# Four-layer graph attention network over a batch of graphs

A Trainium2 kernel in Tile, and a series of changes to it. Each change is traced through the code, then its result is given.

`fast_path` computes four attention layers per graph, and `kernel_body` runs `general_path` afterwards only if the flag `wrong` reads 1. Work is written as Python generators that yield an engine and a ready time; the main loop picks the next step from the estimates in `Plan` and issues its instructions, so these estimates fix the order in which the code writes its tiles. SP and POOL bring in features, weights and edges, PE projects and gathers, ACT copies PSUM results, and DVE multiplies masks into numerators. Tiles come from tagged pools with few slots, such as `pp0` and `pp1` with one each, `hT` with three and `edge0` and `edge1` with one each. Data dependences and slot releases between the issued instructions are turned into waits by the framework.

## The inputs

The reference program's inputs, by name, type and shape:

~~~text
x: float32 [16, 1024, 256]
adj: int32 [16, 1024, 1024]
L0_gnn_W: float32 [256, 256]
L0_gnn_a: float32 [4, 128]
L1_gnn_W: float32 [256, 256]
L1_gnn_a_src: float32 [4, 64]
L1_gnn_a_dst: float32 [4, 64]
L2_gnn_W: float32 [4, 256, 64]
L2_gnn_a_src: float32 [4, 5, 64]
L2_gnn_a_dst: float32 [4, 5, 64]
L2_gnn_bias: float32 [4, 64]
L2_gnn_ln_gamma: float32 [4, 64]
L2_gnn_ln_beta: float32 [4, 64]
L3_gnn_W: float32 [256, 256]
L3_gnn_a: float32 [1, 512]
~~~

## The kernel

This version passes the check below. Parts that the changes do not touch are left out, as marked.

~~~python
import math
from contextlib import ExitStack
import concourse.bass as bass
import concourse.tile as tile
from concourse import mybir
from concourse.masks import make_identity
from concourse._compat import with_exitstack
F32 = mybir.dt.float32
BF16 = mybir.dt.bfloat16
I32 = mybir.dt.int32
I16 = mybir.dt.int16
FP8 = mybir.dt.float8e4
U8 = mybir.dt.uint8
U16 = mybir.dt.uint16
AF = mybir.ActivationFunctionType
ALU = mybir.AluOpType
AX = mybir.AxisListType
P = 128
MASKED = -(2.0**100)
LOWEST = -3.0e38
@with_exitstack
def general_path(
# ... lines 23 to 40 left out
):
    nc = tc.nc
    B, N, F = x.shape
    H, T, HO = a_src_2.shape
    NB = N // P
    KC = F // P
    HALF = 512
    NH = N // HALF
    SLOPE = (0.2, 0.2, 0.01, 0.2)
    HEADS = (H, H, H, 1)
    NSRC = (H, H, T * H, 1)
    VW = F + T * H
    const = ctx.enter_context(tc.tile_pool(name="const", bufs=1))
    state = ctx.enter_context(tc.tile_pool(name="state", bufs=1))
    work = ctx.enter_context(tc.tile_pool(name="work", bufs=3))
    small = ctx.enter_context(tc.tile_pool(name="small", bufs=4))
    ps_t = ctx.enter_context(tc.tile_pool(name="ps_t", bufs=2, space=bass.MemoryType.PSUM))
    ps_o = ctx.enter_context(tc.tile_pool(name="ps_o", bufs=2, space=bass.MemoryType.PSUM))
    ps_m = ctx.enter_context(tc.tile_pool(name="ps_m", bufs=2, space=bass.MemoryType.PSUM))
    ident = const.tile([P, P], F32, name="ident")
    make_identity(nc, ident)
    neg_half = const.tile([P, H], F32, name="neg_half")
    nc.vector.memset(neg_half, -0.5)
    half_off = const.tile([P, 1], F32, name="half_off")
    nc.vector.memset(half_off, -0.5)
    zeros = const.tile([P, H], F32, name="zeros")
    nc.vector.memset(zeros, 0.0)
    def rows(src: bass.AP, offset: int, dims: list, name: str, pool, **kw):
        t = pool.tile([P] + [n for _, n in dims], F32, name=name, **kw)
        nc.sync.dma_start(t, bass.AP(tensor=src.tensor, offset=src.offset + offset, ap=[[0, P]] + dims))
        return t
    wa, wd = [], []
    for layer in range(4):
        wa.append(const.tile([P, KC, F + NSRC[layer]], F32, name=f"wa{layer}"))
        wd.append(const.tile([P, KC, NSRC[layer]], F32, name=f"wd{layer}"))
# ... lines 76 to 82 left out
    with tc.tile_pool(name="prep", bufs=3) as prep:
        w3_in = prep.tile([P, KC, F], F32, name="w3_in")
        nc.sync.dma_start(w3_in, w_3.rearrange("(c p) f -> p c f", p=P))
        for k in range(KC):
            pw = ps_m.tile([P, HALF], F32, name="pm")
# ... lines 88 to 90 left out
        def fold(layer: int, row: bass.AP, to: bass.AP, n: int, k: int):
            prod = prep.tile([P, F], F32, name="prod")
            nc.vector.tensor_mul(prod, wa[layer][:, k, :F], row)
            nc.vector.tensor_reduce(to, prod.rearrange("p (h d) -> p h d", h=n), AX.X, ALU.add)
# ... lines 95 to 110 left out
    x_in = state.tile([P, NB, F], F32, name="x_in")
    adj_c = state.tile([P, NB, N], I16, name="adj_c")
    off01 = state.tile([P, NB], F32, name="off01")
    neg_m = state.tile([P, NB, N], BF16, name="neg_m")
    x_cur = state.tile([P, NB, F], F32, name="x_cur")
    hT = state.tile([P, KC, N], F32, name="hT")
    v_all = [state.tile([P, NB, VW], F32, name=f"v{i}") for i in range(2)]
    att = state.tile([P, NB, F], F32, name="att")
    def load_x(b):
        nc.sync.dma_start(x_in, x[bass.ds(b, 1)].rearrange("o (c p) f -> p (o c) f", p=P))
    def load_adj(b):
        for nb in range(NB):
            raw = work.tile([P, N], I32, name="raw", bufs=2)
            nc.sync.dma_start(raw, adj[bass.ds(b, 1), nb * P : (nb + 1) * P, :].rearrange("o p n -> p (o n)"))
            nc.vector.tensor_scalar(adj_c[:, nb, :], raw, float(T + 1), -1.0, ALU.min, ALU.max)
            far = work.tile([P, N], BF16, name="far", bufs=1)
            nc.scalar.activation(far, adj_c[:, nb, :], AF.Square, bias=half_off, accum_out=off01[:, nb : nb + 1])
    def mask(nb: int, op):
        nc.vector.tensor_scalar(neg_m[:, nb, :], adj_c[:, nb, :], 0.0, MASKED, op, ALU.mult)
    def prepare(layer: int, nb: int, xt: bass.AP):
        cols = slice(nb * P, (nb + 1) * P)
        st = small.tile([P, nc.vector.BN_STATS_DIM], F32, name="st")
        nc.vector.bn_stats(st, xt)
        mv = small.tile([P, nc.vector.BN_AGGR_DIM], F32, name="mv")
        nc.vector.bn_aggr(mv, st)
        rs = small.tile([P, 2], F32, name="rs")
        nc.vector.tensor_scalar_add(rs[:, 0:1], mv[:, 1:2], 1e-5)
        nc.gpsimd.tensor_tensor(rs[:, 1:2], rs[:, 0:1], neg_half[:, 0:1], ALU.pow)
        hn = work.tile([P, F], F32, name="hn")
        nc.vector.tensor_scalar(hn, xt, mv[:, 0:1], rs[:, 1:2], ALU.subtract, ALU.mult)
        ph = ps_m.tile([P, HALF], F32, name="pm")
        for k in range(KC):
            nc.tensor.transpose(ph[:, k * P : (k + 1) * P], hn[:, k * P : (k + 1) * P], ident)
        nc.scalar.activation(hT[:, :, cols], ph[:, :F].rearrange("p (k n) -> p k n", k=KC), AF.Relu)
        width = F + NSRC[layer]
        pv = ps_m.tile([P, HALF], F32, name="pm")
        for k in range(KC):
            nc.tensor.matmul(pv[:, :width], hT[:, k, cols], wa[layer][:, k, :], start=(k == 0), stop=(k == KC - 1))
        nc.scalar.copy(v_all[layer % 2][:, nb, :width], pv[:, :width])
    def over_rows(layer: int, col: int, to: bass.AP):
        for s in range(NH):
            pb = ps_m.tile([P, HALF], F32, name="pm")
            for k in range(KC):
                nc.tensor.matmul(
                    pb,
                    wd[layer][:, k, col : col + 1].to_broadcast([P, P]),
                    hT[:, k, s * HALF : (s + 1) * HALF],
                    start=(k == 0),
                    stop=(k == KC - 1),
                )
            nc.scalar.copy(to[:, s * HALF : (s + 1) * HALF], pb)
    def attend(layer: int, logits: list, mx: bass.AP, src, po: bass.AP, heads: list, sums: bass.AP):
# ... lines 163 to 166 left out
        c = small.tile([P, 4, H], F32, name="c")
# ... lines 168 to 172 left out
        for i, h in enumerate(heads):
            t = logits[i]
            low = work.tile([P, N], F32, name="low")
# ... lines 176 to 178 left out
            pt = ps_t.tile([P, NB, P], F32, name="pt")
            for j in range(NB):
                nc.tensor.transpose(pt[:, j, :], low[:, j * P : (j + 1) * P], ident)
            eT = work.tile([P, NB, P], F32, name="eT", bufs=2)
# ... lines 183 to 186 left out
    def attention(layer: int, pool, finish):
        heads = list(range(HEADS[layer]))
        n = len(heads)
        dst = pool.tile([P, n, N], F32, name="dst")
        for h in heads:
            over_rows(layer, h, dst[:, h, :])
        for nb in range(NB):
            mx = small.tile([P, H], F32, name="mx")
            logits = []
            for h in heads:
                t = work.tile([P, N], F32, name="t", bufs=5)
# ... lines 198 to 201 left out
            po = ps_o.tile([P, HALF], F32, name="po")
            sums = small.tile([P, H], F32, name="sums")
            attend(layer, logits, mx[:, :n], v_all[layer % 2][:, nb, F : F + n], po, heads, sums)
            inv = small.tile([P, H], F32, name="inv")
# ... lines 206 to 212 left out
    def attention_by_type(pool, finish):
        v = v_all[0]
        for h in range(H):
            dst = pool.tile([P, T, N], F32, name="dst_t")
            for t in range(T):
                over_rows(2, t * H + h, dst[:, t, :])
            for nb in range(NB):
                col = lambda t: v[:, nb, F + t * H + h : F + t * H + h + 1]
                is_t = pool.tile([P, T, N], U16, name="is_t")
                for t in range(T):
                    nc.vector.tensor_scalar(is_t[:, t, :], adj_c[:, nb, :], float(t + 1), None, ALU.is_equal)
                w = pool.tile([P, N], F32, name="w")
                nc.vector.scalar_tensor_tensor(w, dst[:, 0, :], col(0), is_t[:, 0, :], ALU.add, ALU.mult)
                for t in range(1, T):
                    z = pool.tile([P, N], F32, name="z", bufs=2)
                    nc.scalar.activation(z, dst[:, t, :], AF.Identity, bias=col(t))
                    nc.vector.copy_predicated(w, is_t[:, t, :], z)
                mx = small.tile([P, H], F32, name="mx")
                lt = work.tile([P, N], F32, name="t", bufs=5)
# ... lines 232 to 234 left out
                po = ps_o.tile([P, HALF], F32, name="po")
                sums = small.tile([P, H], F32, name="sums")
                attend(2, [lt], mx[:, 0:1], None, po, [h], sums)
                inv = small.tile([P, H], F32, name="inv")
# ... lines 239 to 243 left out
    def finish_0(nb: int):
        nc.gpsimd.tensor_add(x_cur[:, nb, :], att[:, nb, :], x_in[:, nb, :])
        prepare(1, nb, x_cur[:, nb, :])
    def finish_1(nb: int):
        nc.gpsimd.tensor_add(x_cur[:, nb, :], att[:, nb, :], x_cur[:, nb, :])
        prepare(2, nb, x_cur[:, nb, :])
    def finish_2(nb: int):
        by_head = lambda ap: ap.rearrange("p (h d) -> p h d", h=H)
        wide = lambda ap: ap.unsqueeze(2).to_broadcast([P, H, HO])
        o = work.tile([P, F], F32, name="o")
        nc.gpsimd.tensor_add(o, att[:, nb, :], bias_r)
        nc.vector.scalar_tensor_tensor(o, o, 0.0, v_all[0][:, nb, :F], ALU.max, ALU.add)
        s = small.tile([P, 4, H], F32, name="s")
# ... lines 257 to 259 left out
        sq = work.tile([P, F], F32, name="sq")
# ... lines 261 to 269 left out
    def graph(b, nxt):
        worst = small.tile([P, 1], F32, name="worst")
        nc.vector.tensor_reduce(worst, off01, AX.X, ALU.max)
        pf = ps_m.tile([P, HALF], F32, name="pm")
        nc.tensor.transpose(pf[0:1, :P], worst, ident)
        far_max = small.tile([1, 1], F32, name="far_max")
        nc.vector.tensor_reduce(far_max, pf[0:1, :P], AX.X, ALU.max)
        typed = small.tile([1, 1], I32, name="typed")
# ... lines 278 to 283 left out
        with tc.tile_pool(name="l0", bufs=1) as pool:
# ... lines 285 to 287 left out
        with tc.tile_pool(name="l1", bufs=1) as pool:
            attention(1, pool, finish_1)
        with tc.If(has_types > 0) as cmp:
            with tc.tile_pool(name="l2t", bufs=1) as pool:
                attention_by_type(pool, finish_2)
        with cmp.Else():
            with tc.tile_pool(name="l2", bufs=1) as pool:
                attention(2, pool, finish_2)
        for nb in range(NB):
            mask(nb, ALU.is_le)
        if nxt is not None:
            load_adj(nxt)
        def finish_3(nb: int):
            y = work.tile([P, F], F32, name="y")
            nc.gpsimd.tensor_add(y, att[:, nb, :], x_cur[:, nb, :])
            nc.sync.dma_start(out[bass.ds(b, 1), nb * P : (nb + 1) * P, :].rearrange("o p f -> p (o f)"), y)
        with tc.tile_pool(name="l3", bufs=1) as pool:
# ... lines 305 to 310 left out
LEAST = 2.0**-40
LIVE = 4
BANKS = 2
TILES = 12
LATE_TILES = 5
LATE = 32
LATE_SUMS = 20
SLACK = 50
FETCH = 15000.0
APART = 5000.0
X_APART = 2000.0
LANDS = 8000.0
BY_DVE = 2
ROW_LEAD = 3
STAGGER = 4
V_ONES = 2
STORE = 2000.0
HOLD = 100
DIRECT = 3
FOLD = 15000.0
DELAY = 12000.0
EARLY = 100
EARLY_EDGES = 110
LOADED = 8
ROWS = 1
ATTS = 3
YS = 2
MANY = 4
PACE = 0.0
AHEAD = 52
TURNS = 2
PAIRS = 3
JOINED = 2
HN_LATE = 400.0
NEAR = 80.0
M_PE = 250.0
M_ACT = 0.0
M_DVE = 250.0
MARGIN = {"PE": M_PE, "ACT": M_ACT, "DVE": M_DVE}
PE_LATE = 210.0
ACT_LATE = 160.0
DVE_LATE = 150.0
POOL_LATE = 100.0
ORDER = (
# ... lines 355 to 361 left out
LATER = 30
LAST = 0
SPREAD = 0
SOONER = 300.0
AT_ONCE = -(10**6)
ACT_STATS = (0,)
SETTLE = 83.0
SECOND = 4000.0
APART_1 = 2000.0
BLOCK = 5000.0
LOOK = 25000.0
WARM = 36
WARM_MAX = 4
WARM_TOP = 4
WARM_ROW = 5
BY_ACT = 2
DIRECT_HEADS = 2
WARM_FOLD = 20
LARGE = ("v_", "x_cur", "mask", "sums", "near", "greatest", "p0", "p1", "p2", "p3", "p4", "p5", "p6", "p7", "p8", "p9", "r_", "po", "pl", "pp", "row", "hT", "raw", "inv")
class Plan:
    def __init__(self):
        self.free = dict.fromkeys(("PE", "ACT", "DVE", "POOL", "SP"), 0.0)
        self.now = 0.0
        self.mode = None
        self.last = None
        self.made = {}
    def spend(self, engine: str, busy: float, more: float = 0.0, reads=(), writes=()):
        start = self.free[engine] if engine == self.last else max(self.free[engine], self.now)
        start = max(start, *(self.made.get(name, 0.0) for name in reads), 0.0)
        self.last = engine
        self.free[engine] = start + busy
        self.now = start + busy + more
        for name in writes:
            self.made[name] = self.now
    def cost(self, engine: str, op: str, a: tuple, k: dict):
        size = lambda ap: math.prod(ap.shape[1:])
        aps = [v for v in (*a, *k.values()) if hasattr(v, "shape")]
        n = max(size(v) for v in aps)
        if engine == "PE":
            out, left = a[0], a[1]
            wide = size(left) > 64
# ... lines 403 to 409 left out
        if op == "dma_start":
            total = math.prod(a[0].shape) * mybir.dt.size(a[0].dtype)
            return (600.0 if engine == "POOL" else 400.0), 2200.0 + total / 180.0
        given = sum(size(v) == 1 for v in aps)
        if engine == "ACT":
            if "accum_out" in k:
                return 328.0 + 0.833 * n + 92.0 * (given - 1), ACT_LATE + 30.0
            if n == 1024:
                return 1000.0, ACT_LATE
# ... lines 419 to 441 left out
            def __getattr__(self, op):
                call = getattr(eng, op)
                def timed(*a, **k):
                    r = call(*a, **k)
                    aps = [v.tensor.name for v in (*a, *k.values()) if hasattr(v, "shape")]
                    own = [n for n in aps if not n.startswith(LARGE)]
                    plan.spend(name, *plan.cost(name, op, a, k), own[aps[0] in own :], own[: aps[0] in own])
                    return r
                return timed
        return Timed()
@with_exitstack
def kernel_body(ctx: ExitStack, tc: tile.TileContext, *args: bass.AP):
    nc = tc.nc
    keep = ctx.enter_context(tc.tile_pool(name="keep", bufs=1))
    wrong = keep.tile([1, 1], I32, name="wrong")
    fast_path(tc, keep, wrong, *args)
    again = nc.values_load(wrong[0:1, 0:1], min_val=0, max_val=1)
    with tc.If(again > 0):
        general_path(tc, *args)
# ... lines 461 to 482 left out
):
# ... lines 484 to 496 left out
    G, N, F = x.shape
    H, T, HO = a_src_2.shape
    NB = N // P
    KC = F // P
    QUAD = 4
    NQ2 = NB // 2
    SLOPE = (0.2, 0.2, 0.01, 0.2)
    HEADS = (H, H, H, 1)
    LAYERS = len(HEADS)
    WIDTH = [F // n + 2 for n in HEADS]
    VW = max(n * w for n, w in zip(HEADS, WIDTH))
    MAXN = max(HEADS)
    const = ctx.enter_context(tc.tile_pool(name="const", bufs=1))
    ident = const.tile([P, P], F32, name="ident")
    make_identity(nc, ident)
    neg_half = const.tile([P, NB], F32, name="neg_half")
    nc.vector.memset(neg_half, -0.5)
    ones = const.tile([P, P // 2], F32, name="ones")
    nc.vector.memset(ones, 1.0)
    wide_of = [const.tile([P, 2 * P // 2 + 4 * MAXN], F32, name=f"wide{k}") for k in range(3)]
# ... lines 517 to 519 left out
    greatest = const.tile([P, G * LAYERS], F32, name="greatest")
    sums = const.tile([P, G * NB], F32, name="sums")
    def rows(src: bass.AP, offset: int, dims: list):
        return bass.AP(tensor=src.tensor, offset=src.offset + offset, ap=[[0, P]] + dims)
    wa = [const.tile([P, KC, HEADS[i], WIDTH[i]], F32, name=f"wa{i}") for i in range(LAYERS)]
    bias_r, gamma_r, beta_r = (const.tile([P, F], F32, name=n) for n in ("bias_r", "gamma_r", "beta_r"))
    graphs = ctx.enter_context(tc.tile_pool(name="graphs", bufs=LIVE))
    units = ctx.enter_context(tc.tile_pool(name="units", bufs=3))
    probs = ctx.enter_context(tc.tile_pool(name="probs", bufs=1))
    work = ctx.enter_context(tc.tile_pool(name="work", bufs=2))
    small = ctx.enter_context(tc.tile_pool(name="small", bufs=4))
    dram = ctx.enter_context(tc.tile_pool(name="dram", bufs=3, space=bass.MemoryType.DRAM))
    ps_r = ctx.enter_context(tc.tile_pool(name="ps_r", bufs=1, space=bass.MemoryType.PSUM))
    ps_o = ctx.enter_context(tc.tile_pool(name="ps_o", bufs=2, space=bass.MemoryType.PSUM))
    ps_p = ctx.enter_context(tc.tile_pool(name="ps_p", bufs=1, space=bass.MemoryType.PSUM))
    scratch = ps_o.tile([P, 512], F32, name="po")
    def keep_warm(count: int):
        for _ in range(count):
            nc.tensor.transpose(scratch[:, :P], ident, ident)
# ... lines 539 to 545 left out
    def free_banks():
        if not spare and at_tile[0] == len(tiles) and not covered and opened and all(opened):
            spare.append(0)
            banks.extend(opened[-2:])
        mine = [k for k in range(BANKS) if banks[k] is not None]
        if spare and banks[BANKS + spare[0] % 2] is not None:
            mine.append(BANKS + spare[0] % 2)
        return mine
    def free_bank():
        mine = free_banks()
        return max(1.0, min(banks[k] for k in mine)) if mine else False
    def bank():
        k = min(free_banks(), key=lambda k: banks[k])
        banks[k] = None
        if k >= BANKS:
            spare[0] += 1
            return ps_o.tile([P, 512], F32, name="po"), k
        return ps_p.tile([P, 512], F32, name=f"pp{k}"), k
    def drop(k: int):
        banks[k] = plan.now
    def free_for(u: "Unit"):
        return free_bank() or (u is main[0] and free_wide())
    def bank_for(u: "Unit"):
        if free_bank() and (u is not main[0] or not free_wide() or free_bank() <= free_wide()):
            t, k = bank()
            return t, lambda: drop(k)
        t, k = wide_bank()
        return t[:, :512], lambda: leave_wide(k)
    wide_free = [0.0, 0.0]
    def free_wide():
        return max(1.0, min((t for t in wide_free if t is not None), default=0.0)) if any(t is not None for t in wide_free) else False
    def wide_bank(dt=F32):
        k = wide_free.index(min(t for t in wide_free if t is not None))
        wide_free[k] = None
        return ps_r.tile([P, 4096 // mybir.dt.size(dt)], dt, name=f"r{k}"), k
    def leave_wide(k: int):
        wide_free[k] = plan.now
    folded = {}
    def weights(layer: int):
        own = layers[0][0]
        yield "SP", lambda: own.g.x is not None and (
            layer == 0 or (layer < 2 or layer - 2 in folded) and own.row and len(own.row) > DIRECT_HEADS and own.row[DIRECT_HEADS][1] + DELAY * (layer - 1) + 1.0
        )
        p, slot = numerators()
        n = HEADS[layer]
        w = F // n
        given, turned_w = (p[:, i * KC * F : (i + 1) * KC * F].rearrange("p (c f) -> p c f", c=KC) for i in range(2))
        edge = small.tile([P, 32], F32, name=f"edge{layer % 2}", bufs=1)
        dve.memset(edge, 0.0)
        if n == 1:
            turned_w = given
        if layer == 2:
            for k in range(KC):
                sp.dma_start(
                    given[:, k].rearrange("p (h e) -> p h e", h=H),
                    w_2[:, k * P : (k + 1) * P, :].rearrange("h p e -> p h e"),
                )
        else:
            sp.dma_start(given, (w_0, w_1, None, w_3)[layer].rearrange("(c p) f -> p c f", p=P))
        part = lambda src, offset, dims: bass.AP(tensor=src.tensor, offset=src.offset + offset, ap=dims)
        if n == 1:
            of_edge = edge[:, : 2 * KC].rearrange("p (k c) -> p k c", k=KC)
            for c in range(2):
                sp.dma_start(of_edge[:, :, c], part(a_3, c * F, [[1, P], [P, KC]]))
        else:
            of_edge = edge[:, : KC * 2 * n].rearrange("p (k c) -> p k c", k=KC)
            for i in range(2):
                to = edge[i * HO : (i + 1) * HO, 2 * i : 2 * i + 24].rearrange("p (k z) -> p k z", z=12)
                for c in range(2):
                    src, offset, apart = (
# ... lines 616 to 620 left out
        if layer == 2:
            for t, e in ((bias_r, bias_2), (gamma_r, gamma_2), (beta_r, beta_2)):
                sp.dma_start(t, rows(e, 0, [[1, F]]))
        landed = plan.now + (FOLD if layer else 4000.0)
        yield "PE", lambda: free_bank() and max(landed, free_bank())
        pw, at = bank()
        for k in range(KC):
            for c in range(KC):
                to = c * KC + k
                pe.transpose(pw[:, to * P : (to + 1) * P], given[:, k, c * P : (c + 1) * P], ident)
        yield "ACT", None, AT_ONCE
        if n == 1:
            act.copy(wa[layer][:, :, 0, :F], pw.rearrange("p (k f) -> p k f", k=KC))
        else:
            act.copy(turned_w, pw.rearrange("p (c f) -> p c f", c=KC))
            act.copy(wa[layer][:, :, :, :w], given.rearrange("p k (h e) -> p k h e", h=n))
        drop(at)
        yield "PE", free_bank, AT_ONCE + 1
        pa, at = bank()
        for k in range(KC):
# ... lines 641 to 649 left out
        yield "ACT", None, AT_ONCE
        act.copy(wa[layer][:, :, :, w : w + 2], pa[:, : KC * 2 * n].rearrange("p (k h c) -> p k h c", k=KC, h=n))
        drop(at)
        leave(slot, 2)
        folded[layer] = plan.now
        if not layer:
            keep_warm(WARM_FOLD)
    def load(g: "Graph"):
        yield "SP", lambda: (g.b < LIVE or layers[g.b - LIVE][0].g.done) and (
            g.b == 0
            or g.b == 1
            and layers[0][0].g.here
            and layers[0][0].g.here + SECOND
            or g.b > 1
            and layers[g.b - 1][0].g.here
            and len(layers[0][0].row) > DIRECT_HEADS
        )
        g.x = graphs.tile([P, NB, F], F32, name="x_cur")
        pieces = NB if g.b > 1 else 2
        for k in range(pieces):
            c, q = k * 2 // pieces, k % (pieces // 2)
            some = slice(q * NB // pieces, (q + 1) * NB // pieces)
            of = x[g.b].rearrange("(q p c) f -> c p q f", p=P, c=2)[c][:, some]
            if k and g.b > 1:
                apart = plan.free["SP"] + X_APART
                yield "SP", lambda: apart
            sp.dma_start(g.x[:, c * NQ2 + some.start : c * NQ2 + some.stop, :], of)
        g.here = plan.now
    def load_edges(g: "Graph"):
        old = layers[g.b - LIVE][-1] if g.b >= LIVE else None
        yield "POOL", lambda: (
            (old is None or len(old.ps) == old.many * NB and old.g.checked)
            and (g.b == 0 or layers[g.b - 1][0].g.loaded)
            and (g.b > 1 or g.here)
            and (g.b or layers[0][0].g.here)
            and (g.b != 1 or len(layers[0][0].g.at) == NQ2)
            and max([1.0] + ([layers[g.b - 1][0].g.loaded or 0.0] if g.b else [layers[0][0].g.here]) + ([layers[0][0].g.at[-1] + 4000.0] if g.b == 1 else []) + ([] if old is None else [old.ps[-1][2]]))
        )
        g.cast = 1.0
        g.edges = graphs.tile([P, NQ2, N], BF16, name="mask")
        if g.b:
            near = dram.tile([N, N // 2], BF16, name="near", bufs=2)
            to = near.bitcast(FP8)
        if g.b == 0:
            pool.tensor_copy(sums[:, 0:1], g.x[:, NB - 1, 0:1])
            blocks = [dram.tile([N, P], BF16, name=f"block{q}", bufs=1) for q in range(NQ2)]
            begun = plan.now
            for q in range(NQ2):
                if q == NQ2 // 2:
                    yield "POOL", lambda: g.centred and max(1.0, g.centred)
                pool.dma_start(blocks[q].bitcast(FP8), adj[0, :, q * 2 * P : (q + 1) * 2 * P])
            there = [begun + BLOCK * (q + 1) for q in range(NQ2)]
            for q in range(NQ2):
                yield "SP", lambda: there[q]
                sp.dma_start(g.edges[:, q, :], blocks[q], transpose=True)
                g.at.append(plan.now + 1000.0)
            g.loaded = g.at[0]
            add(g.until + 2 * STEPS, looked_over(g), g.at[-1] + LOOK)
            add(g.until + 2 * STEPS, settled(g), g.at[-1] + LOOK)
            return
        pieces = pieces_of(g)
        for k in range(0, N, N // pieces):
            yield "POOL", lambda: g.cast
            pool.dma_start(to[k : k + N // pieces, :], adj[g.b, k : k + N // pieces, :])
            g.cast = plan.free["POOL"] + (APART if g.b > 1 else APART_1)
        there = plan.now + (FETCH if g.b <= 1 else LANDS)
        for q in range(NQ2):
            yield "SP", lambda: there
            sp.dma_start(g.edges[:, q, :], near[:, q * P : (q + 1) * P], transpose=True)
        g.loaded = plan.now + 3000.0
        g.at = [g.loaded] * NQ2
        add(g.until + 2 * STEPS, looked_over(g), plan.now)
        add(g.until + 2 * STEPS, settled(g), plan.now)
    def settled(g: "Graph"):
        yield "POOL", lambda: max(g.loaded, 1.0)
        nc.gpsimd.drain()
        plan.spend("POOL", SETTLE * pieces_of(g))
    def pieces_of(g: "Graph"):
        return NB if g.b > 1 else 4
    def looked_over(g: "Graph"):
        e = g.edges.bitcast(FP8)
        for k in range(2 * NQ2):
            yield "ACT", lambda: max(g.loaded, 1.0)
            seen = work.tile([P, N], FP8, name="seen", bufs=1)
            at = g.b * NB + k
            of = e[:, k // 2, (k % 2) * N : (k % 2 + 1) * N]
            act.activation(seen, of, AF.Square, bias=-0.5, accum_out=sums[:, at : at + 1], saturate=False)
        g.checked = True
    def mask(g: "Graph", j: int):
        e = g.edges[:, j % NQ2, :].bitcast(FP8)
        return e.rearrange("p (n r c) -> p r n c", r=2, c=2)[:, :, :, j // NQ2]
    def by_blocks(ap: bass.AP):
        return ap.rearrange("p (r n) -> p r n", r=2)
    pairs = []
    def free_for_all(u: "Unit", count: int):
        if count == 1:
            return free_for(u)
        mine = sorted(banks[k] for k in free_banks())
        return len(mine) >= count and max(1.0, mine[count - 1])
    def normal(es: list, rs: bass.AP):
        u = es[0].u
        for e in es:
            e.hn = []
            for i in range(2):
                at = nb = 2 * e.pair + i
                e.hn.append(work.tile([P, F], F32, name="hn", bufs=2 * TURNS))
                (dve if i and (u is main[0] or either()[1] == "DVE") else pool).tensor_scalar(
                    e.hn[-1], u.g.x[:, nb, :], rs[:, 0, at : at + 1], rs[:, 2, at : at + 1], ALU.add, ALU.mult
                )
        made = plan.now + HN_LATE
        before = [pairs[e.at - PAIRS] for e in es if e.at >= PAIRS]
        yield "PE", lambda: (
            (u is main[0] or rowed[0])
            and free_for_all(u, len(es))
            and not any(e.left for e in before)
            and max(made, free_for_all(u, len(es)), *(e.read for e in before))
        )
        for e in es:
            ph, e.leave = bank_for(u)
            e.ph = ph.rearrange("p (k i n) -> p k i n", k=KC, i=2)
# ... lines 770 to 773 left out
        for e in es:
            yield "ACT", None, AT_ONCE
            e.hT = work.tile([P, KC, 2 * P], F32, name="hT", bufs=PAIRS)
            act.activation(e.hT, e.ph.rearrange("p k i n -> p k (i n)"), AF.Relu)
            e.leave()
            for i in range(2):
                add(u.until, project(e, i), plan.now)
    def project(e, i: int):
        u = e.u
        width = u.n * (u.w + 2)
        yield "PE", lambda: u.layer in folded and (u is main[0] or rowed[0]) and free_for(u) and max(folded[u.layer], free_for(u))
        pv, left = bank_for(u)
        for k in range(KC):
            for c in range(0, P, P // 2):
                at = i * P + c
                pe.matmul(
                    pv[c : c + P // 2, :width],
                    e.hT[:, k, at : at + P // 2],
                    wa[u.layer][:, k, :, :].rearrange("p h e -> p (h e)"),
                    start=(k == 0),
                    stop=(k == KC - 1),
                )
        e.left -= 1
        e.read = plan.now
        yield "ACT", None, AT_ONCE
        act.copy(u.v[:, 2 * e.pair + i, :width], pv[:, :width])
        left()
        u.left -= 1
        u.there = plan.now
    def merged(st: bass.AP, rs: bass.AP, w: int, eps: float, eng=pool):
        m0, m1, q0, q1 = st[:, :, 0, 1], st[:, :, 1, 1], st[:, :, 0, 2], st[:, :, 1, 2]
        shift, spread, inv = (rs[:, i, :] for i in range(3))
        eng.tensor_tensor(inv, m0, m1, ALU.subtract)
        eng.tensor_tensor(spread, q0, q1, ALU.add)
        eng.tensor_tensor(inv, inv, inv, ALU.mult)
        eng.tensor_tensor(shift, m0, m1, ALU.add)
        eng.tensor_scalar(inv, inv, 0.25, eps, ALU.mult, ALU.add)
        eng.tensor_scalar(spread, spread, 1.0 / w, 0.0, ALU.mult, ALU.add)
        eng.tensor_tensor(spread, spread, inv, ALU.add)
        pool.tensor_tensor(inv, spread, neg_half, ALU.pow)
        eng.tensor_scalar(shift, shift, -0.5, 0.0, ALU.mult, ALU.add)
    def prepare(u: "Unit"):
# ... lines 816 to 825 left out
        if n > 1 or u.g.b >= G - 2:
            u.v = u.vals = units.tile([P, NB, VW], F32, name="v")
        else:
            u.v = u.vals = units.tile([P, NB, width], F32, name="v_one", bufs=V_ONES)
# ... lines 830 to 832 left out
        st = small.tile([P, NB, 2, 3], F32, name="st", bufs=2)
        rs = small.tile([P, 3, NB], F32, name="rs", bufs=4)
        if by_act:
            for i in range(2 * NB):
# ... lines 837 to 841 left out
                seen = work.tile([P, N], FP8, name="seen", bufs=1)[:, : 2 * F].bitcast(BF16)
# ... lines 843 to 891 left out
        top = small.tile([P, 1], F32, name="top", bufs=3)
# ... lines 893 to 908 left out
        c = small.tile([P, 4, MAXN], F32, name="c", bufs=2)
        S, D, U, L = (c[:, i, :n] for i in range(4))
# ... lines 911 to 913 left out
        arg = small.tile([P, 5, MAXN, NB], F32, name="arg", bufs=2)[:, :, :n, :]
# ... lines 915 to 917 left out
        u.fac = small.tile([P, 2, n, NB], F32, name=f"fac{n}", bufs=3)
# ... lines 919 to 939 left out
        u.inv = small.tile([P, n, NB], F32, name=f"inv{n}", bufs=3)
        direct = u is main[0] or n == 1 and u.g.b >= G - DIRECT
        if direct:
# ... lines 943 to 961 left out
            else:
                yield "DVE", None, AT_ONCE
                over = units.tile([P, N], F32, name="rows_one", bufs=1)
# ... lines 965 to 973 left out
        row = small.tile([P, P // 2], F32, name="row", bufs=1)
# ... lines 975 to 977 left out
        line = dram.tile([MAXN * NB, P], F32, name="line")
# ... lines 979 to 981 left out
        for h in range(len(u.row), n):
            yield "SP", lambda: (u.before is None or len(u.before.ps) == u.before.many * NB) if n == 1 else taken(ROWS, 4 * u.turn + h)
            if n > 1:
                over = units.tile([P, N], F32, name="rows", bufs=ROWS)
            else:
                over = units.tile([P, N], F32, name="rows_one", bufs=1)
# ... lines 988 to 991 left out
    def turned(to, of):
        for half in range(0, P, P // 2):
            pe.matmul(to[half : half + P // 2, : P // 2], of, ident[:, half : half + P // 2])
    def taken(count: int, k: int):
        k -= count
        return k < 0 or main[k // H].weighed > k % H
    def with_bias(u: "Unit", v: bass.AP):
        yield "POOL", lambda: not flats or (flats[-1].gathered == 2 * H and flats[-1].last)
        flats.append(u)
        u.vals = units.tile([P, NB, VW], F32, name="v_flat", bufs=1)
# ... lines 1002 to 1032 left out
    def room():
        return min((t for t in p_free if t is not None), default=None)
    def numerators():
        k = p_free.index(room())
        p_free[k] = None
        p_holds[k] = 2
        return probs.tile([P, N], F32, name=f"p{k}"), k
    def leave(k: int, holds: int = 1):
        p_holds[k] -= holds
        if not p_holds[k]:
            p_free[k] = plan.now
    rowed = [0]
    flats = []
    def row_due():
        if rowed[0] == len(main) * H or rowed[0] * NB - at_tile[0] > ROW_LEAD or not free_wide():
            return False
        u, h = main[rowed[0] // H], rowed[0] % H
        return len(u.row) > h and max(u.row[h][1], free_wide())
    def spread_row():
        u, h = main[rowed[0] // H], rowed[0] % H
        rowed[0] += 1
        r, k = wide_bank()
        act.copy(r, u.row[h][0])
        u.across[h] = r, k, plan.now
        u.weighed += 1
    def cover(u: "Unit", h: int, j: int):
        r, at, _ = u.across[h]
        p, k = numerators()
        dve.scalar_tensor_tensor(
            by_blocks(p), by_blocks(r), u.fac[:, 0, h, j : j + 1], mask(u.g, j), ALU.max, ALU.mult
        )
        covered.extend((u, c, h, j, p[:, c * half_n : (c + 1) * half_n], k, plan.now) for c in range(2))
        if j == NB - 1:
            leave_wide(at)
# ... lines 1067 to 1101 left out
    def rows_of(ap: bass.AP):
        return ap.rearrange("(q p c) f -> c q p f", p=P, c=2)
    def sums_bank(w: int):
        return ps_o.tile([P, 512], F32, name="po")[:, : QUAD * w].rearrange("p (q e) -> p q e", q=QUAD)
# ... lines 1106 to 1134 left out
    def evacuate(u: "Unit", i: int, h: int, po, turn: int):
# ... lines 1136 to 1138 left out
        if (u, h) not in taking:
            finishing[0] += 1
            taking[u, h] = [work.tile([P, NB, w + 1], F32, name="att", bufs=ATTS), 0]
# ... lines 1142 to 1155 left out
    def either():
        idle = at_tile[0] == len(tiles) and plan.free["DVE"] <= plan.free["POOL"] + SOONER
        return (dve, "DVE") if idle else (pool, "POOL")
    def finish(u: "Unit", h: int, att, total):
# ... lines 1160 to 1173 left out
        if u.layer == 2:
# ... lines 1175 to 1178 left out
            s = small.tile([P, 4, NB], F32, name="s", bufs=ATTS)
            st = small.tile([P, NB, 2, 3], F32, name="st64", bufs=ATTS)
# ... lines 1181 to 1240 left out
    def last_sums(u: "Unit"):
# ... lines 1242 to 1259 left out
        def result(po, nb: int):
            inv = u.inv[:, 0, nb : nb + 1]
            dve.reciprocal(inv, po[:, w : w + 1])
            y = work.tile([P, F], F32, name="y", bufs=YS)
            ys.append(None)
            dve.scalar_tensor_tensor(y, po[:, :w], inv, u.g.x[:, nb, :], ALU.mult, ALU.add)
            return y
        last = u is layers[-1][-1]
        def leaves(po, k, nb: int):
# ... lines 1269 to 1272 left out
            else:
                inv = u.inv[:, 0, nb : nb + 1]
                dve.reciprocal(inv, po[:, w : w + 1])
                y = work.tile([P, F], F32, name="y", bufs=YS)
# ... lines 1277 to 1318 left out
    bad = small.tile([P, 4], F32, name="bad", bufs=1)
    summed = []
    def others_right():
        yield "DVE", lambda: len(summed) == G * LAYERS - 1 and all(us[0].g.checked for us in layers) and max(summed)
        few = greatest[:, : G * LAYERS - 1]
        dve.tensor_scalar(few, few, 1.0 / LEAST, None, ALU.is_le)
        dve.tensor_reduce(bad[:, 0:1], few, AX.X, ALU.min)
        yield "DVE", None
        dve.tensor_scalar(sums, sums, N / 4.0, None, ALU.not_equal)
        dve.tensor_reduce(bad[:, 1:2], sums, AX.X, ALU.max)
        dve.tensor_tensor(bad[:, 3:4], bad[:, 1:2], bad[:, 0:1], ALU.is_ge)
        dve.tensor_scalar(bad[:, 3:4], bad[:, 3:4], 1.0, None, ALU.add)
    layers = []
    for b in range(G):
# ... lines 1333 to 1336 left out
        for layer in range(LAYERS):
            u = Unit()
            u.g, u.layer, u.n, u.w = g, layer, HEADS[layer], F // HEADS[layer]
            u.finished, u.row, u.weighed, u.spent, u.left = {}, [], 0, False, NB
            u.ps, u.out = [], 0
            u.many = 2 if b == G - 1 else MANY
            u.across, u.gathered, u.v_done, u.added = {}, 0, False, 0
            u.gate, u.kept = 0, None
            u.shared, u.ready = layer < 2, 0.0
            layers[b].append(u)
    main = [layers[b][k] for b, k in ORDER]
    assert G == len(ORDER) // 3 and len(set(ORDER)) == len(ORDER)
    STEPS = H * NB
    turn = {(u.g.b, u.layer): k * STEPS for k, u in enumerate(main)}
    turn_of = {u: k for k, u in enumerate(main)}
    begins = []
    for b, us in enumerate(layers):
        us[0].g.until = turn[b, 0] - LOADED
        begins.append((turn[b, 0] - EARLY, load(us[0].g), us[0].g.until))
        begins.append((turn[b, 0] - EARLY_EDGES, load_edges(us[0].g), us[0].g.until))
        for k, u in enumerate(us):
            u.past = us[k - 1] if k else None
            if u.n > 1:
                at = turn[b, k] // STEPS
                u.turn = at
                u.held = main[at - 3] if at >= 3 else None
                u.until = turn[b, k]
                begins.append((turn[b, k] - AHEAD, prepare(u), u.until))
            else:
                u.held = layers[b - V_ONES][k] if b >= V_ONES else None
                u.before = layers[b - 1][k] if b else None
                if b >= G - 2:
                    u.held = main[b - G - 1] if len(main) > 2 else None
                if b == G - 3:
                    u.gate = len(main) * STEPS - HOLD
                u.until = turn[b, 2] + 2 * STEPS + STEPS // 2 if b < G - 1 else -(10**5)
                begins.append((turn[b, 2] + STEPS // 2, prepare(u), u.until))
    for layer in range(LAYERS):
        begins.append((-(10**6), weights(layer), turn[0, min(layer, 2)] + (layer > 2) * STEPS - 5 * STEPS // 4))
    begins.append((len(main) * STEPS, others_right(), 10**6))
    begins.sort(key=lambda e: e[0])
    jobs = []
    def add(until, gen, ready, first=None):
        jobs.append([until, ready, *(first or next(gen))[:2], gen])
    first = sorted(range(NB), key=lambda j: (j % NQ2, j))
    tiles = [(u, h, j) for u in main for h in range(H) for j in (first if u is main[0] else range(NB))]
    while True:
        while begins and (begins[0][0] <= at_tile[0] or not jobs):
            _, gen, until = begins.pop(0)
            add(until, gen, 0.0)
        can = []
        def offer(engine, ready, until, what):
            can.append((max(plan.free[engine], ready), until, engine, what))
        if row_due():
            offer("ACT", row_due(), at_tile[0], "row")
        if at_tile[0] < len(tiles) and room() is not None:
            u, h, j = tiles[at_tile[0]]
            if h in u.across and u.g.loaded and u.ready:
                offer("DVE", max(u.across[h][-1], u.g.at[j % NQ2], u.ready, room()), at_tile[0] + SLACK, "cover")
        first = reach()
        if first:
            offer("PE", first[0], at_tile[0] + SLACK, "gather")
        for job in jobs:
            ready = job[3] is None or job[3]()
# ... lines 1401 to 1404 left out
        if not can:
            assert not jobs and not begins and at_tile[0] == len(tiles), "nothing can go on"
            break
        best = {}
        for e in ("SP", "POOL", "DVE", "ACT", "PE"):
            mine = [c for c in can if c[2] == e]
            if mine:
                first = min(c[0] for c in mine)
                best[e] = min((c for c in mine if c[0] <= first + NEAR), key=lambda c: c[1])
        when, _, engine, what = min(best.values(), key=lambda c: c[0])
        plan.now, plan.last = when, None
        if what == "row":
            spread_row()
        elif what == "cover":
# ... lines 1419 to 1427 left out
                wait = 0.0 if step[0] == engine else MARGIN.get(step[0], 40.0) if at_tile[0] < len(tiles) else 40.0
                what[0] = step[2] if len(step) > 2 else what[0]
                what[1:4] = [(when if step[0] == engine else plan.now) + wait, *step[:2]]
    nc.vector.tensor_scalar(bad[:, 2:3], greatest[:, G * LAYERS - 1 :], 1.0 / LEAST, bad[:, 3:4], ALU.is_le, ALU.is_lt)
    pb = ps_p.tile([P, 512], F32, name="pp0")
    nc.tensor.transpose(pb[0:1, :P], bad[:, 2:3], ident)
    nc.vector.tensor_reduce(wrong, pb[0:1, :P], AX.X, ALU.max)
_INS = [
    "x",
    "adj",
# ... lines 1438 to 1451 left out
def build(shapes):
    import concourse.bacc as bacc
    nc = bacc.Bacc("TRN2", target_bir_lowering=False, num_devices=1)
    args = [
        nc.dram_tensor(f"in_{n}_dram", s, mybir.dt.from_np(t), kind="ExternalInput").ap() for n, s, t in shapes
    ]
    args.append(nc.dram_tensor("out_0_dram", shapes[0][1], F32, kind="ExternalOutput").ap())
    with tile.TileContext(nc) as tc:
        kernel_body(tc, *args)
    return nc
def kernel(**inputs):
    import numpy as np
    from concourse.bass_utils import run_bass_kernel_spmd
    arrays = {n: np.ascontiguousarray(inputs[n]) for n in _INS}
    nc = build([(n, a.shape, a.dtype) for n, a in arrays.items()])
    r = run_bass_kernel_spmd(nc, [{f"in_{n}_dram": a for n, a in arrays.items()}], core_ids=[0])
    return r.results[0]["out_0_dram"]
~~~

## The check

Each version is built for the chip and then run in the instruction-level simulator with its race detector on. The run must end, and the outputs must be finite and agree with the reference within bounds. A version can fail by a data race (a PSUM bank conflict among them), a semaphore race, a deadlock, NaN or inf, wrong values, a read of memory that it has not written, or a refusal by the build. The simulator fills memory that was never written with NaN and refuses most reads of bytes that still belong to an earlier tile. Tile gives a tile its slot at its first write; tiles of one tag take their slots in the order in which the code first writes them, while other ready work may be reordered; a deadlock over slots is found when the kernel is built.

## Change 1, to the kernel above

~~~diff
--- before.py
+++ after.py
@@ -1373,7 +1373,6 @@
                 begins.append((turn[b, 2] + STEPS // 2, prepare(u), u.until))
     for layer in range(LAYERS):
         begins.append((-(10**6), weights(layer), turn[0, min(layer, 2)] + (layer > 2) * STEPS - 5 * STEPS // 4))
-    begins.append((len(main) * STEPS, others_right(), 10**6))
     begins.sort(key=lambda e: e[0])
     jobs = []
     def add(until, gen, ready, first=None):
@@ -1428,10 +1427,17 @@
                 wait = 0.0 if step[0] == engine else MARGIN.get(step[0], 40.0) if at_tile[0] < len(tiles) else 40.0
                 what[0] = step[2] if len(step) > 2 else what[0]
                 what[1:4] = [(when if step[0] == engine else plan.now) + wait, *step[:2]]
-    nc.vector.tensor_scalar(bad[:, 2:3], greatest[:, G * LAYERS - 1 :], 1.0 / LEAST, bad[:, 3:4], ALU.is_le, ALU.is_lt)
+    bad = small.tile([P, 4], F32, name="bad", bufs=1)
+    nc.vector.tensor_scalar(greatest, greatest, 1.0 / LEAST, None, ALU.is_le)
+    nc.vector.tensor_reduce(bad[:, 0:1], greatest, AX.X, ALU.min)
+    nc.vector.tensor_scalar(bad[:, 0:1], bad[:, 0:1], 1.0, None, ALU.not_equal)
+    nc.vector.tensor_scalar(sums, sums, N / 4.0, None, ALU.not_equal)
+    nc.vector.tensor_reduce(bad[:, 1:2], sums, AX.X, ALU.max)
+    nc.vector.tensor_tensor(bad[:, 2:3], bad[:, 0:1], bad[:, 1:2], ALU.max)
     pb = ps_p.tile([P, 512], F32, name="pp0")
     nc.tensor.transpose(pb[0:1, :P], bad[:, 2:3], ident)
-    nc.vector.tensor_reduce(wrong, pb[0:1, :P], AX.X, ALU.max)
+    nc.vector.tensor_reduce(bad[0:1, 3:4], pb[0:1, :P], AX.X, ALU.max)
+    nc.vector.tensor_copy(wrong, bad[0:1, 3:4])
 _INS = [
     "x",
     "adj",
~~~

The change removes the scheduled `others_right` job and computes the whole verdict after the main loop, in a second tile named `bad`, with a final copy into `wrong`. Two things are to be checked: whether the new `bad` tile gets its single slot despite the earlier tile of that tag, and whether every column of `greatest` and `sums` is written before the closing reductions read it.

In the printed code the outer `bad` is named by `others_right` and by the closing lines. With its entry gone from `begins`, that generator is never started, so the outer tile is never written. A slot is given at the first write, so the single slot of tag `bad` is free when the reduction into the new `bad[:, 0:1]` asks for it.

`looked_over` runs 2 * NQ2 = NB steps per graph and fills column `g.b * NB + k`, which makes all G * NB columns of `sums`. The passing kernel reads columns 0 to G * LAYERS - 2 of `greatest` in `others_right` and the last one after the loop, so each has a writer ahead of those reads, and the diff removes none of these. The loop is left only when `not jobs and not begins and at_tile[0] == len(tiles)` holds. Every writer is therefore issued before the closing reductions, which wait for it.

Columns 0 and 1 of `bad` hold 1 for a fault, column 2 their maximum in all 128 partitions. The transpose and reduction leave 0 or 1 for `wrong`, inside the bounds of `values_load`.

Verdict: it passes the check.

Result: the version passed the check.

## Change 2, to the kernel above

~~~diff
--- before.py
+++ after.py
@@ -681,9 +681,8 @@
             (old is None or len(old.ps) == old.many * NB and old.g.checked)
             and (g.b == 0 or layers[g.b - 1][0].g.loaded)
             and (g.b > 1 or g.here)
-            and (g.b or layers[0][0].g.here)
             and (g.b != 1 or len(layers[0][0].g.at) == NQ2)
-            and max([1.0] + ([layers[g.b - 1][0].g.loaded or 0.0] if g.b else [layers[0][0].g.here]) + ([layers[0][0].g.at[-1] + 4000.0] if g.b == 1 else []) + ([] if old is None else [old.ps[-1][2]]))
+            and max([1.0] + ([layers[g.b - 1][0].g.loaded or 0.0] if g.b else []) + (layers[0][0].g.at if g.b == 1 else []) + ([] if old is None else [old.ps[-1][2]]))
         )
         g.cast = 1.0
         g.edges = graphs.tile([P, NQ2, N], BF16, name="mask")
~~~

The change simplifies when `load_edges` may start: graph 0 no longer takes `g.here` as its ready time, and graph 1 no longer adds 4000 to graph 0's last `g.at`. Two things are to be checked: whether graph 0's `pool.tensor_copy` from `g.x` stays ordered after the load, and whether graph 1's casts into `near` can be issued earlier without a cyclic wait against graph 0's transposes.

For graph 0 the ready time becomes `max([1.0])`, but the condition `(g.b > 1 or g.here)` stays, and the dropped `(g.b or layers[0][0].g.here)` tested the same `g.here`. `load` sets `g.here` after issuing both of its DMAs, the second of which writes blocks NQ2 to NB - 1. So `pool.tensor_copy(sums[:, 0:1], g.x[:, NB - 1, 0:1])` is issued behind the DMA that writes its source, and this read after a write becomes a wait. The ready time never supplied that order.

Graph 1 still requires `layers[0][0].g.loaded` and `len(layers[0][0].g.at) == NQ2`. Both hold only after graph 0's loop has issued every cast on POOL and every transpose on SP. Removing the 4000 moves graph 1's four casts forward in planned time, not ahead of those instructions.

Graph 0's transposes need their `block{q}` casts and the first of four `mask` slots. Graph 1's casts write `near`, another tag, which graph 0 does not use. None of these casts and transposes of graph 0 waits for graph 1, so no circle exists.

Verdict: it passes the check.

Result: the version passed the check.

## Change 3, on top of change 2

~~~diff
--- before.py
+++ after.py
@@ -327,7 +327,7 @@
 STORE = 2000.0
 HOLD = 100
 DIRECT = 3
-FOLD = 15000.0
+FOLD = 25000.0
 DELAY = 12000.0
 EARLY = 100
 EARLY_EDGES = 110
@@ -370,13 +370,12 @@
 APART_1 = 2000.0
 BLOCK = 5000.0
 LOOK = 25000.0
-WARM = 36
+WARM = 66
 WARM_MAX = 4
-WARM_TOP = 4
-WARM_ROW = 5
+WARM_TOP = 5
+WARM_ROW = 6
 BY_ACT = 2
 DIRECT_HEADS = 2
-WARM_FOLD = 20
 LARGE = ("v_", "x_cur", "mask", "sums", "near", "greatest", "p0", "p1", "p2", "p3", "p4", "p5", "p6", "p7", "p8", "p9", "r_", "po", "pl", "pp", "row", "hT", "raw", "inv")
 class Plan:
     def __init__(self):
@@ -584,13 +583,13 @@
     def weights(layer: int):
         own = layers[0][0]
         yield "SP", lambda: own.g.x is not None and (
-            layer == 0 or (layer < 2 or layer - 2 in folded) and own.row and len(own.row) > DIRECT_HEADS and own.row[DIRECT_HEADS][1] + DELAY * (layer - 1) + 1.0
+            layer == 0 or own.row and len(own.row) > DIRECT_HEADS and own.row[DIRECT_HEADS][1] + DELAY * (layer - 1) + 1.0
         )
         p, slot = numerators()
         n = HEADS[layer]
         w = F // n
         given, turned_w = (p[:, i * KC * F : (i + 1) * KC * F].rearrange("p (c f) -> p c f", c=KC) for i in range(2))
-        edge = small.tile([P, 32], F32, name=f"edge{layer % 2}", bufs=1)
+        edge = small.tile([P, 32], F32, name="edge", bufs=1)
         dve.memset(edge, 0.0)
         if n == 1:
             turned_w = given
@@ -652,8 +651,6 @@
         drop(at)
         leave(slot, 2)
         folded[layer] = plan.now
-        if not layer:
-            keep_warm(WARM_FOLD)
     def load(g: "Graph"):
         yield "SP", lambda: (g.b < LIVE or layers[g.b - LIVE][0].g.done) and (
             g.b == 0
@@ -682,7 +679,7 @@
             and (g.b == 0 or layers[g.b - 1][0].g.loaded)
             and (g.b > 1 or g.here)
             and (g.b != 1 or len(layers[0][0].g.at) == NQ2)
-            and max([1.0] + ([layers[g.b - 1][0].g.loaded or 0.0] if g.b else []) + (layers[0][0].g.at if g.b == 1 else []) + ([] if old is None else [old.ps[-1][2]]))
+            and max(1.0, plan.now if old is None else old.ps[-1][2], *(layers[0][0].g.at if g.b == 1 else ()))
         )
         g.cast = 1.0
         g.edges = graphs.tile([P, NQ2, N], BF16, name="mask")
~~~

The change retimes start-up constants, drops the warm-up after the first fold, gives all `weights` layers one `edge` tag, and loosens the start conditions of `weights` and `load_edges`. Two things are to be checked: whether each `dve.memset(edge, 0.0)` can get the single slot without waiting on work queued behind it, and whether `numerators` always finds a free slot when `weights` calls it.

Each layer writes its `edge` by `dve.memset`, and its second PE step after `landed`, the matmuls into `pa`, reads it. Call `own.row[DIRECT_HEADS][1]` R. Layer 1 may start at R + 1, layer 2 at R + 12001, layer 3 at R + 24001. Layer 1's first PE step is offered only from `landed`, which with `FOLD` = 25000 lies past R + 25001. Layer 2's memset is therefore issued while layer 1's `edge` still has its readers to come. The tag has one slot: one held, none free.

The circle closes as follows. Layer 2's memset waits for that slot. The slot waits for layer 1's matmuls into `pa`. PE comes to them behind the gathers planned meanwhile, and those need numerators that `cover` writes on DVE, queued behind the memset. The build deadlocks on tag `edge`. Layer 3's memset has the same fault, but stands after layer 2's in the tag's order.

`numerators` takes one `p{k}` per layer, given back by `leave(slot, 2)`. These are other tags, and a slot there cannot return the one of `edge`.

Verdict: it deadlocks.

Result: the version deadlocked.

~~~text
DeadlockException: Deadlock detected!
Tile edge_825 (needed by I-826, InstMemset from kernel.py::444) is waiting for a slot of tag 'edge' (without tag= or offset=, a tile's tag is its name) of pool 'small' (bufs=1); all of that tag's slots are held by edge_586.
If the tiles on a line above must be live at the same time, raise bufs= for their tag or give some of them another tag.
  line 1462, in kernel: nc = build([(n, a.shape, a.dtype) for n, a in arrays.items()])
  line 1455, in build: with tile.TileContext(nc) as tc:
~~~

## Change 4, on top of change 2

~~~diff
--- before.py
+++ after.py
@@ -590,7 +590,7 @@
         n = HEADS[layer]
         w = F // n
         given, turned_w = (p[:, i * KC * F : (i + 1) * KC * F].rearrange("p (c f) -> p c f", c=KC) for i in range(2))
-        edge = small.tile([P, 32], F32, name=f"edge{layer % 2}", bufs=1)
+        edge = small.tile([P, 32], F32, name="edge", bufs=1)
         dve.memset(edge, 0.0)
         if n == 1:
             turned_w = given
~~~

The change replaces the two alternating `edge` tags in `weights` with one tag that has a single buffer. Two things are to be checked: whether one layer's PE reads of `edge` can finish without any instruction queued behind the next layer's `dve.memset`, and whether the start condition of `weights` keeps successive layers' uses of `edge` from overlapping in the emitted order.

The PE step that reads `edge` follows `landed = plan.now + (FOLD if layer else 4000.0)`, taken after the layer's DMAs. For layer 1 it lies more than 15000 behind the memset. In that time the planner issues other work: `cover` on DVE writes numerators and gathers on PE consume them. Layer 1's transposes into `pw` and matmuls into `pa` come to PE behind those gathers, so its reads do rest on DVE instructions issued later than its own memset.

The start condition with R for `own.row[DIRECT_HEADS][1]` gives layer 1 R + 1 and layer 2 R + 12001. `layer - 2 in folded` makes layer 2 look at layer 0, not at layer 1. Since `DELAY` = 12000 is less than `FOLD` = 15000, layer 2's memset is issued before layer 1's reads.

With one slot, held by layer 1's tile, the memset waits for the matmuls into `pa`; these stand behind gathers; the gathers wait for covers; the covers are queued on DVE behind the memset. No member can move, and the build finds the deadlock on tag `edge`.

Verdict: it deadlocks.

Result: the version deadlocked.

~~~text
DeadlockException: Deadlock detected!
Tile edge_818 (needed by I-819, InstMemset from kernel.py::445) is waiting for a slot of tag 'edge' (without tag= or offset=, a tile's tag is its name) of pool 'small' (bufs=1); all of that tag's slots are held by edge_576.
If the tiles on a line above must be live at the same time, raise bufs= for their tag or give some of them another tag.
  line 1465, in kernel: nc = build([(n, a.shape, a.dtype) for n, a in arrays.items()])
  line 1458, in build: with tile.TileContext(nc) as tc:
~~~

## Change 5, on top of change 2

This one passes the check and is taken as given; later changes start from it.

~~~diff
--- before.py
+++ after.py
@@ -652,8 +652,6 @@
         drop(at)
         leave(slot, 2)
         folded[layer] = plan.now
-        if not layer:
-            keep_warm(WARM_FOLD)
     def load(g: "Graph"):
         yield "SP", lambda: (g.b < LIVE or layers[g.b - LIVE][0].g.done) and (
             g.b == 0
~~~

## Change 6, on top of change 5

~~~diff
--- before.py
+++ after.py
@@ -327,7 +327,7 @@
 STORE = 2000.0
 HOLD = 100
 DIRECT = 3
-FOLD = 15000.0
+FOLD = 25000.0
 DELAY = 12000.0
 EARLY = 100
 EARLY_EDGES = 110
@@ -370,13 +370,12 @@
 APART_1 = 2000.0
 BLOCK = 5000.0
 LOOK = 25000.0
-WARM = 36
+WARM = 66
 WARM_MAX = 4
-WARM_TOP = 4
-WARM_ROW = 5
+WARM_TOP = 5
+WARM_ROW = 6
 BY_ACT = 2
 DIRECT_HEADS = 2
-WARM_FOLD = 20
 LARGE = ("v_", "x_cur", "mask", "sums", "near", "greatest", "p0", "p1", "p2", "p3", "p4", "p5", "p6", "p7", "p8", "p9", "r_", "po", "pl", "pp", "row", "hT", "raw", "inv")
 class Plan:
     def __init__(self):
@@ -584,7 +583,7 @@
     def weights(layer: int):
         own = layers[0][0]
         yield "SP", lambda: own.g.x is not None and (
-            layer == 0 or (layer < 2 or layer - 2 in folded) and own.row and len(own.row) > DIRECT_HEADS and own.row[DIRECT_HEADS][1] + DELAY * (layer - 1) + 1.0
+            layer == 0 or own.row and len(own.row) > DIRECT_HEADS and own.row[DIRECT_HEADS][1] + DELAY * (layer - 1) + 1.0
         )
         p, slot = numerators()
         n = HEADS[layer]
@@ -680,7 +679,7 @@
             and (g.b == 0 or layers[g.b - 1][0].g.loaded)
             and (g.b > 1 or g.here)
             and (g.b != 1 or len(layers[0][0].g.at) == NQ2)
-            and max([1.0] + ([layers[g.b - 1][0].g.loaded or 0.0] if g.b else []) + (layers[0][0].g.at if g.b == 1 else []) + ([] if old is None else [old.ps[-1][2]]))
+            and max(1.0, plan.now if old is None else old.ps[-1][2], *(layers[0][0].g.at if g.b == 1 else ()))
         )
         g.cast = 1.0
         g.edges = graphs.tile([P, NQ2, N], BF16, name="mask")
~~~

The change raises `FOLD` and the warm-up constants, deletes the unused `WARM_FOLD`, and loosens the start conditions of `weights` and `load_edges`, keeping the two alternating `edge` tags. Two things are to be checked: whether `numerators` has a free slot at every call from `weights`, and whether layers sharing an `edge` tag are emitted so that the later `dve.memset` never waits on work queued behind it.

`numerators` picks an entry through `p_free.index(room())`, and `leave(slot, 2)` returns it. Layers 1, 2 and 3 hold one `p{k}` each, on tags other than those of `edge`, so this place does not decide.

Layers 1 and 3 share `edge1`, one slot. With R for `own.row[DIRECT_HEADS][1]`, layer 1 starts from R + 1 and layer 3 from R + 24001. `layer - 2 in folded`, which held layer 3 until layer 1 was folded, is gone. Layer 1's PE step waits for `landed`: a DMA adds at least 400 + 2200 to `plan.now`, and `FOLD` adds 25000, so it comes after R + 27600. Layer 3's memset is issued first. `edge0` is safe, as layer 0 is folded before `own.row` exists.

Layer 3's memset waits for the only slot of `edge1`. Layer 1's tile keeps it until the matmuls into `pa`. PE reaches those behind gathers planned in between, which need numerators that `cover` writes on DVE behind that memset. The circle is closed and the build deadlocks on `edge1`.

Verdict: it deadlocks.

Result: the version deadlocked.

~~~text
DeadlockException: Deadlock detected!
Tile edge1_1110 (needed by I-1111, InstMemset from kernel.py::444) is waiting for a slot of tag 'edge1' (without tag= or offset=, a tile's tag is its name) of pool 'small' (bufs=1); all of that tag's slots are held by edge1_586.
If the tiles on a line above must be live at the same time, raise bufs= for their tag or give some of them another tag.
  line 1462, in kernel: nc = build([(n, a.shape, a.dtype) for n, a in arrays.items()])
  line 1455, in build: with tile.TileContext(nc) as tc:
~~~
